# A change to a kernel

A Trainium2 kernel in raw Bass for eight cores. Each change is traced through the code before it is run; then its result is given, and at the end why.

## The inputs

From the reference program:

~~~python
kernel_name = 'mk_seq_preln_d1_jaxref_1024_004a15'
def setup_inputs(seed: int = 0):
    np.random.seed(seed)
    _w = jnp.asarray
    def _L0_attn_setup():
        import jax, jax.numpy as jnp
        import numpy as np
        key = jax.random.key(seed)
        ks = jax.random.split(key, 6)
        B, S, E, N, D = (2, 2048, 1024, 16, 64)
        x = jax.random.normal(ks[0], (B, S, E), dtype=jnp.float32)
        proj_weight = jax.random.normal(ks[1], (E, N, D), dtype=jnp.float32) / jnp.sqrt(float(E))
        attn_weight = jax.random.normal(ks[2], (N, D, D), dtype=jnp.float32) * 0.02
        value_weight = jax.random.normal(ks[3], (N, D, D), dtype=jnp.float32) * 0.02
        lim = 1.0 / np.sqrt(E)
        out_w = jax.random.uniform(ks[4], (E, E), dtype=jnp.float32, minval=-lim, maxval=lim)
        out_b = jax.random.uniform(ks[5], (E,), dtype=jnp.float32, minval=-lim, maxval=lim)
        return {'x': x, 'proj_weight': proj_weight, 'attn_weight': attn_weight, 'value_weight': value_weight, 'out_w': out_w, 'out_b': out_b}
    _L0_attn_in = _L0_attn_setup()
    def _L0_ffn_setup():
        import jax, jax.numpy as jnp
        import numpy as np
        HIDDEN = 1024
        INNER = 4096
        def _weight_quant(w):
            scale = 1.0 / jnp.clip(jnp.mean(jnp.abs(w)), 1e-05)
            wq = jnp.clip(jnp.round(w * scale), -1.0, 1.0) / scale
            return w + jax.lax.stop_gradient(wq - w)
        def _act_quant(x):
            scale = 127.0 / jnp.clip(jnp.max(jnp.abs(x), axis=-1, keepdims=True), 1e-05)
            xq = jnp.clip(jnp.round(x * scale), -128.0, 127.0) / scale
            return x + jax.lax.stop_gradient(xq - x)
        def _bitlinear(x, w):
            return jnp.einsum('bsi,oi->bso', _act_quant(x), _weight_quant(w))
        key = jax.random.key(seed)
        k0, k1, k2, k3 = jax.random.split(key, 4)
        x = jax.random.normal(k0, (4, 2048, HIDDEN), dtype=jnp.float32)
        w_gate = jax.random.normal(k1, (INNER, HIDDEN), dtype=jnp.float32) / np.sqrt(HIDDEN)
        w_up = jax.random.normal(k2, (INNER, HIDDEN), dtype=jnp.float32) / np.sqrt(HIDDEN)
        w_down = jax.random.normal(k3, (HIDDEN, INNER), dtype=jnp.float32) / np.sqrt(INNER)
        return {'x': x, 'w_gate': w_gate, 'w_up': w_up, 'w_down': w_down}
    _L0_ffn_in = _L0_ffn_setup()
    _d = {
        "L0_attn_x": _L0_attn_in["x"],
        "L0_attn_proj_weight": _L0_attn_in["proj_weight"],
        "L0_attn_attn_weight": _L0_attn_in["attn_weight"],
        "L0_attn_value_weight": _L0_attn_in["value_weight"],
        "L0_attn_out_w": _L0_attn_in["out_w"],
        "L0_attn_out_b": _L0_attn_in["out_b"],
        "L0_ffn_w_gate": _L0_ffn_in["w_gate"],
        "L0_ffn_w_up": _L0_ffn_in["w_up"],
        "L0_ffn_w_down": _L0_ffn_in["w_down"],
    }
    _x0 = _d["L0_attn_x"]
    _d["L0_attn_x"] = jax.random.normal(jax.random.fold_in(jax.random.key(seed), 1), (4, 4096, 1024), dtype=_x0.dtype)
    del _x0
    return _d
~~~

## The kernel

This version passes the check below.

~~~python
import numpy as np
import concourse.bass as bass
import concourse.mybir as mybir
from concourse.bass_utils import run_bass_kernel_spmd
from contextlib import ExitStack
F32 = mybir.dt.float32
BF16 = mybir.dt.bfloat16
F8 = mybir.dt.float8e4
ALU = mybir.AluOpType
AFT = mybir.ActivationFunctionType
AX = mybir.AxisListType
M23 = 1.5 * 2.0**23
S, E = 4096, 1024
SEQ = 2048
INNER = 4096
NP = 8
NB = 8
NT = 32
NRC = 32
NBK = 32
NIT = NBK * NRC
NBT = NIT // 2
NTT = SEQ // 128
NIB = INNER // 512
NCH = 24
FIRST = ([("q", 0, k) for k in range(4)] +
         [("ws",), ("v", 0, 0), ("mht",), ("v", 0, 1), ("mhb",), ("v", 0, 2),
          ("mt", 0), ("mb", 0)])
JOB_AFTER = {t: ("v", 0, 3 + t) for t in range(5)}
for _p in range(1, NP):
    _jobs = ([("q", _p, k) for k in range(4)] + [("mt", _p), ("mb", _p)] +
             [("v", _p, k) for k in range(8)])
    for _k, _j in enumerate(_jobs):
        JOB_AFTER[64 * (_p - 1) + 6 + 4 * _k] = _j
JOB_NO = {j: i for i, j in enumerate(FIRST + [JOB_AFTER[t] for t in sorted(JOB_AFTER)])}
def stored_before(s):
    return sum(1 for u in range(s) if u % 8 >= 2 and u % 4 == s % 4)
def tile_after(s):
    if s < 0 or s % 2:
        return None
    r = 4 * (s // 8 + 1) + (s % 8) // 2
    return r if r < NT else None
TR_NO = {("x", 0): 0}
for _i in range(NTT + 1):
    if _i + 1 < NTT:
        TR_NO["x", _i + 1] = len(TR_NO)
    if _i >= 1:
        for _c in range(4):
            TR_NO["g", _i - 1, _c] = len(TR_NO)
def build_program():
    nc = bass.Bass("TRN2", target_bir_lowering=False)
    x_full = nc.dram_tensor("x_full", [S, E], F32, kind="ExternalInput").ap()
    pw_h = nc.dram_tensor("pw", [E, E], F32, kind="ExternalInput").ap()
    awp_h = nc.dram_tensor("awp", [8 * 128, 64], F32, kind="ExternalInput").ap()
    vwp_h = nc.dram_tensor("vwp", [8 * 128, 64], F32, kind="ExternalInput").ap()
    owT_h = nc.dram_tensor("owT", [E, E], F32, kind="ExternalInput").ap()
    ob_h = nc.dram_tensor("ob", [1, E], F32, kind="ExternalInput").ap()
    wgT_h = nc.dram_tensor("wgT", [E, INNER], F32, kind="ExternalInput").ap()
    wuT_h = nc.dram_tensor("wuT", [E, INNER], F32, kind="ExternalInput").ap()
    wdT_h = nc.dram_tensor("wdT", [INNER, E], F32, kind="ExternalInput").ap()
    id32_h = nc.dram_tensor("id32", [128, 128], F32, kind="ExternalInput").ap()
    idbf_h = nc.dram_tensor("idbf", [128, 128], BF16, kind="ExternalInput").ap()
    msk_h = nc.dram_tensor("msk", [8, 16], F32, kind="ExternalInput").ap()
    y_h = nc.dram_tensor("y", [SEQ, E], F32, kind="ExternalOutput").ap()
    h_d = nc.dram_tensor("h_d", [NP, 128, 2, S], BF16, kind="Internal").ap()
    at_d = nc.dram_tensor("at_d", [NTT, 128, NP, 2, 128], BF16, kind="Internal").ap()
    rc_d = nc.dram_tensor("rc_d", [NBK, 2, 512], F32, kind="Internal").ap()
    wgq_h = nc.dram_tensor("wgq", [128, NIB, 8, 512], F8, kind="Internal").ap()
    wuq_h = nc.dram_tensor("wuq", [128, NIB, 8, 512], F8, kind="Internal").ap()
    wdq_h = nc.dram_tensor("wdq", [128, 32, E], F8, kind="Internal").ap()
    def w_chunk(c):
        if c < 8:
            return wgT_h[c * 128:(c + 1) * 128, :]
        if c < 16:
            return wuT_h[(c - 8) * 128:(c - 7) * 128, :]
        if c < 24:
            return wdT_h[(c - 16) * 512:(c - 15) * 512, :].rearrange("(t q) n -> q t n", q=128)
        return owT_h[(c - 24) * 512:(c - 23) * 512, :].rearrange("(t q) n -> q t n", q=128)
    es = ExitStack()
    sem = lambda n: es.enter_context(nc.semaphore(n))
    def alloc(st, n, s, d):
        return st.enter_context(nc.sbuf_tensor(n, s, d))
    def psum(st, n, d=F32, w=512):
        return st.enter_context(nc.psum_tensor(n, [128, w], d))
    id32 = alloc(es, "id32s", [128, 128], F32)
    idb = alloc(es, "idb", [128, 128], BF16)
    ones32 = alloc(es, "ones32", [128, 128], F32)
    onesb = alloc(es, "onesb", [128, 32], BF16)
    msk = alloc(es, "msks", [8, 16], F32)
    eps_t = alloc(es, "eps_t", [128, 1], F32)
    asum = alloc(es, "asum", [128, 48], F32)
    asum3 = alloc(es, "asum3", [128, 3], F32)
    wbar = alloc(es, "wbar", [128, 3], F32)
    sw = alloc(es, "sw", [128, 3], F32)
    m23 = alloc(es, "m23", [128, 2], F32)
    mhp = alloc(es, "mhp", [128, NP, NB], F32)
    mh = alloc(es, "mh", [128, NP], F32)
    mhB = alloc(es, "mhB", [128, 16], F32)
    mx = alloc(es, "mx", [8, 2], F32)
    mrhs = alloc(es, "mrhs", [8, 16], F32)
    mq = alloc(es, "mq", [128, 4], F32)
    bn = alloc(es, "bn", [128, 2, 12], F32)
    mv = alloc(es, "mv", [128, 2, 2], F32)
    sd = alloc(es, "sd", [128, 2], F32)
    rs = alloc(es, "rs", [128, 2], F32)
    cb = alloc(es, "cb", [128, 2, 8], F32)
    t16 = alloc(es, "t16", [128, 16], F32)
    rcp = alloc(es, "rcp", [128, 8], F32)
    at = ExitStack()
    raw = alloc(at, "raw", [128, 2, 4096], F32)
    hb = alloc(at, "hb", [128, 2, 2, S], BF16)
    bd = alloc(at, "bd", [128, 4, NP, 128], BF16)
    hst = alloc(at, "hst", [128, 4, 2, 512], BF16)
    with ExitStack() as p1:
        xa = alloc(p1, "xa", [128, 4, E], F32)
        lnt = alloc(p1, "lnt", [128, 2, E], F32)
        lhi = alloc(p1, "lhi", [128, 2, E], BF16)
        llo = alloc(p1, "llo", [128, 2, E], BF16)
        lnT_hi = alloc(p1, "lnT_hi", [128, 2, 8, 512], BF16)
        lnT_lo = alloc(p1, "lnT_lo", [128, 2, 8, 512], BF16)
        pw_hi = alloc(p1, "pw_hi", [128, 8, E], BF16)
        pw_lo = alloc(p1, "pw_lo", [128, 8, E], BF16)
        bdf = alloc(p1, "bdf", [128, 2, NP, 128], F32)
        pth = [psum(p1, f"pth{i}", BF16, 1024) for i in range(2)]
        ptl = [psum(p1, f"ptl{i}", BF16, 1024) for i in range(2)]
        ph = [psum(p1, f"ph{i}") for i in range(4)]
    with ExitStack() as p2:
        vv = [alloc(p2, "vv0", [128, 2, NRC, 128], BF16)]
        qq = [alloc(p2, "qq0", [128, 2, SEQ], BF16)]
        ow_hi = alloc(p2, "ow_hi", [128, NP, E], BF16)
        ow_lo = alloc(p2, "ow_lo", [128, NP, E], BF16)
        vv.append(alloc(p2, "vv1", [128, 2, NRC, 128], BF16))
        qq.append(alloc(p2, "qq1", [128, 2, SEQ], BF16))
        w32 = alloc(p2, "w32", [128, 4, 1024], F32)
        wlo = alloc(p2, "wlo", [128, 4, 1024], BF16)
        qb = alloc(p2, "qb", [128, 2, 4096], F8)
        sums = alloc(p2, "sums", [128, 512], F32)
        rbc = alloc(p2, "rbc", [128, 512], F32)
        at32 = alloc(p2, "at32", [128, 512], F32)
        ahl = alloc(p2, "ahl", [128, 4, 2, 128], BF16)
        ps = [psum(p2, f"ps{i}") for i in range(4)]
        psm = psum(p2, "psm")
        av1 = psum(p2, "av1")
        av0 = psum(p2, "av0")
        pm = psum(p2, "pm")
    av = [av0, av1]
    at.close()
    ff = ExitStack()
    f_wg = alloc(ff, "f_wg", [128, NIB, 8, 512], F8)
    f_wu = alloc(ff, "f_wu", [128, NIB, 8, 512], F8)
    f_gq = alloc(ff, "f_gq", [128, INNER], BF16)
    f_gT = alloc(ff, "f_gT", [128, INNER], BF16)
    atl = alloc(ff, "atl", [128, 2, NP, 2, 128], BF16)
    xr = alloc(ff, "xr", [128, 2, E], F32)
    obb = alloc(ff, "obb", [128, E], F32)
    f_xT = alloc(ff, "f_xT", [128, 2, E], BF16)
    alloc(ff, "ow_kept", [128, 2, NP, E], BF16)
    xr2 = alloc(ff, "xr2", [128, 2, E], F32)
    f_d = alloc(ff, "f_d", [128, E], F32)
    f_xq = alloc(ff, "f_xq", [128, E], BF16)
    f_sg = alloc(ff, "f_sg", [128, 2, 512], F32)
    f_bn = alloc(ff, "f_bn", [128, 12], F32)
    f_mv = alloc(ff, "f_mv", [128, 2], F32)
    f_c = alloc(ff, "f_c", [128, 8], F32)
    f_sc = alloc(ff, "f_sc", [128, 2, 4], F32)
    f_mx = alloc(ff, "f_mx", [128, 16], F32)
    f_fo = alloc(ff, "f_fo", [128, 2], F32)
    f_gu = alloc(ff, "f_gu", [128, INNER], F32)
    f_wd = alloc(ff, "f_wd", [128, 32, E], F8)
    pf_g = [psum(ff, f"pf_g{i}") for i in range(2)]
    pf_u = [psum(ff, f"pf_u{i}") for i in range(2)]
    pf_t = [psum(ff, f"pf_t{i}", BF16, 1024) for i in range(2)]
    pf_d = [psum(ff, f"pf_d{i}") for i in range(2)]
    ff.close()
    def x_row(i):
        return (xr if i % 4 < 2 else xr2)[:, i % 2, :]
    d_c = sem("d_c"); v_c = sem("v_c"); d_bd = sem("d_bd"); g_bd0 = sem("g_bd0")
    g_bd = sem("g_bd")
    d_xa = [sem(f"d_xa{i}") for i in range(4)]
    d_pw = [sem(f"d_pw{i}") for i in range(8)]
    a_pw = sem("a_pw"); g_pw = sem("g_pw")
    v_var = sem("v_var"); a_std = sem("a_std"); v_ln = sem("v_ln"); a_hi = sem("a_hi")
    v_lo = sem("v_lo"); t_tr = sem("t_tr"); a_ht = sem("a_ht"); v_lt = sem("v_lt")
    t_h = sem("t_h"); a_hh = sem("a_hh"); v_hl = sem("v_hl")
    d_hs = [sem(f"d_hs{i}") for i in range(4)]
    d_raw = [sem("d_raw0"), sem("d_raw1")]; a_wa = sem("a_wa")
    v_as = sem("v_as"); v_mh = sem("v_mh"); t_ms = sem("t_ms"); v_ms = sem("v_ms")
    d_hb = [sem("d_hb0"), sem("d_hb1")]
    t_s = sem("t_s"); a_e = sem("a_e"); v_wl = sem("v_wl"); t_av = sem("t_av")
    v_sm = sem("v_sm"); d_t = sem("d_t"); v_rc = sem("v_rc")
    d_rs = sem("d_rs"); d_rb = sem("d_rb"); v_at = sem("v_at")
    g_ah = sem("g_ah"); d_ah = sem("d_ah")
    a_tq = sem("a_tq"); g_ow = sem("g_ow"); o_wq = [sem("o_wq0"), sem("o_wq1")]
    d_ob = sem("d_ob"); d_x = [sem(f"d_x{i}") for i in range(4)]; g_xb = sem("g_xb")
    d_atl = [sem("d_atl0"), sem("d_atl1")]
    f_op = sem("f_op"); f_x1 = sem("f_x1")
    d_wg = [sem(f"d_wg{i}") for i in range(NIB)]
    d_wu = [sem(f"d_wu{i}") for i in range(NIB)]
    d_wd = [sem(f"d_wd{i}") for i in range(4)]
    f_var = sem("f_var"); f_std = sem("f_std"); f_xqd = sem("f_xqd")
    f_tr = sem("f_tr"); f_te = sem("f_te")
    f_g = sem("f_g"); f_si = sem("f_si"); f_u = sem("f_u"); f_gud = sem("f_gud")
    f_gqd = sem("f_gqd"); f_dn = sem("f_dn"); f_y = sem("f_y")
    d_y = [sem(f"d_y{i}") for i in range(4)]
    job_bank = {("v", 0, 0): psm, ("v", 0, 1): av1, ("v", 0, 2): av0}
    for k in range(4):
        job_bank["q", 0, k] = ps[k]
    pm_before, last = {}, None
    for j in JOB_NO:
        if j not in job_bank:
            pm_before[j] = last
            last = j
    def h_part(s, l):
        if s % 8 < 2:
            return hb[:, s % 8, l, (s // 8) * 512:(s // 8 + 1) * 512]
        return hst[:, s % 4, l, :]
    blk = es.enter_context(nc.Block())
    @blk.sync
    def _(sy):
        def load_x(r):
            if r >= 4:
                sy.wait_ge(v_ln, r - 3)
            sy.dma_start(out=xa[:, r % 4, :],
                         in_=x_full[r * 128:(r + 1) * 128, :]).then_inc(d_xa[r % 4], 16)
        sy.dma_start(out=idb[:], in_=idbf_h).then_inc(d_c, 16)
        for r in range(4):
            load_x(r)
        for o in (0, 512):
            for k in range(8):
                sy.dma_start(out=raw[:, k // 4, (k % 4) * E + o:(k % 4) * E + o + 512],
                             in_=pw_h[k * 128:(k + 1) * 128, o:o + 512]).then_inc(d_pw[k], 16)
        sy.dma_start(out=id32[:], in_=id32_h).then_inc(d_c, 16)
        sy.dma_start(out=msk[:], in_=msk_h).then_inc(d_c, 16)
        sy.wait_ge(g_bd0, 1)
        for k, src in ((0, awp_h), (1, vwp_h)):
            sv = src.rearrange("(p t d) e -> t d p e", p=NP, t=2)
            for t in range(2):
                sy.dma_start(out=bdf[64 * t:64 * t + 64, k, :, 64 * t:64 * t + 64],
                             in_=sv[t]).then_inc(d_bd, 16)
        for s in range(-1, 64):
            if tile_after(s + 1) is not None:
                r = tile_after(s + 1)
                if r == 4:
                    load_x(4)
                    load_x(5)
                if r + 2 < NT:
                    load_x(r + 2)
            if s >= 8 and s % 2 == 0 and (s - 8) // 2 < NCH:
                c = (s - 8) // 2
                if c < 2:
                    sy.wait_ge(a_pw, 16)
                    sy.wait_ge(g_pw, 16)
                else:
                    sy.wait_ge(a_wa, 2 * c - 2)
                sy.dma_start(out=raw[:, c % 2, :], in_=w_chunk(c)).then_inc(d_raw[c % 2], 16)
        def load_hb(p):
            sy.dma_start(out=hb[:, p % 2], in_=h_d[p]).then_inc(d_hb[p % 2], 16)
        def load_raw(c):
            if c < 2:
                sy.wait_ge(a_wa, 48)
            elif c < NCH + 2:
                sy.wait_ge(a_tq, c - 1)
            sy.dma_start(out=raw[:, c % 2, :], in_=w_chunk(c)).then_inc(d_raw[c % 2], 16)
        load_raw(0)
        load_raw(1)
        for n in range(NBK):
            if n == 28:
                sy.wait_ge(g_ow, 2)
                sy.wait_ge(o_wq[0], 16 * NCH // 2)
                sy.wait_ge(o_wq[1], 16 * NCH // 2)
                for ib in range(NIB):
                    sy.dma_start(out=f_wg[:, ib], in_=wgq_h[:, ib]).then_inc(d_wg[ib], 16)
            if n == 29:
                sy.wait_ge(t_s, 2 * 128 * 7)
                sy.wait_ge(t_av, 64 * 7)
                for ib in range(4):
                    sy.dma_start(out=f_wu[:, ib], in_=wuq_h[:, ib]).then_inc(d_wu[ib], 16)
                sy.dma_start(out=obb[:], in_=ob_h.partition_broadcast(128)).then_inc(d_ob, 16)
            if n == 30:
                sy.wait_ge(d_ah, 16 * 29)
                for i in range(2):
                    sy.dma_start(out=x_row(i),
                                 in_=x_full[i * 128:(i + 1) * 128, :]).then_inc(d_x[i], 16)
                    sy.dma_start(out=atl[:, i], in_=at_d[i]).then_inc(d_atl[i], 16)
            sy.wait_ge(v_sm, n + 1)
            for g in range(4):
                sy.dma_start(out=t16[:, 4 * g:4 * g + 4],
                             in_=sums[32 * g:32 * g + 1, :]).then_inc(d_t, 16)
            if n % 4 == 3 and (n + 1) // 4 + 1 < NP:
                p = (n + 1) // 4
                sy.wait_ge(t_s, 2 * 128 * p)
                for k in range(4):
                    sy.wait_ge(d_hs[k], 16 * stored_before(64 + k))
                load_hb(p + 1)
            if n == NBK - 1:
                sy.wait_ge(t_s, 2 * NIT)
                for ib in range(4, NIB):
                    sy.dma_start(out=f_wu[:, ib], in_=wuq_h[:, ib]).then_inc(d_wu[ib], 16)
                sy.wait_ge(t_av, NBT)
                for i in range(2, 4):
                    sy.dma_start(out=x_row(i),
                                 in_=x_full[i * 128:(i + 1) * 128, :]).then_inc(d_x[i], 16)
            sy.wait_ge(v_rc, n + 1)
            if n:
                sy.wait_ge(v_at, n)
            sy.dma_start(out=rc_d[n].rearrange("h (q c) -> q h c", c=4),
                         in_=rcp[:].rearrange("q (h c) -> q h c", h=2)
                         ).then_inc(d_rs, 16)
            sy.wait_ge(d_rs, 16 * (n + 1))
            for hx in range(2):
                sy.dma_start(out=rbc[64 * hx:64 * hx + 64, :],
                             in_=rc_d[n, hx:hx + 1, :].partition_broadcast(64)
                             ).then_inc(d_rb, 16)
            if n + 2 < NCH + 2:
                load_raw(n + 2)
        sy.wait_ge(g_ah, NBK)
        sy.wait_ge(d_ah, 16 * NBK)
        for k in range(4):
            sy.dma_start(out=f_wd[:, 8 * k:8 * (k + 1)],
                         in_=wdq_h[:, 8 * k:8 * (k + 1)]).then_inc(d_wd[k], 16)
        for i in range(2, NTT):
            if i >= 4:
                sy.wait_ge(d_y[i % 4], 16 * (i // 4))
                sy.dma_start(out=x_row(i),
                             in_=x_full[i * 128:(i + 1) * 128, :]).then_inc(d_x[i % 4], 16)
            sy.wait_ge(f_op, 2 * (i - 1))
            sy.dma_start(out=atl[:, i % 2], in_=at_d[i]).then_inc(d_atl[i % 2], 16)
    @blk.gpsimd
    def _(gp):
        gp.memset(bdf[:], 0.0)
        gp.drain().then_inc(g_bd0, 1)
        for u in range(16):
            k, o = u % 8, (u // 8) * 512
            gp.wait_ge(a_pw, u + 1)
            gp.tensor_tensor(pw_lo[:, k, o:o + 512],
                             raw[:, k // 4, (k % 4) * E + o:(k % 4) * E + o + 512],
                             pw_hi[:, k, o:o + 512], ALU.subtract).then_inc(g_pw, 1)
        gp.wait_ge(d_bd, 64)
        for k in range(2):
            gp.tensor_copy(bd[:, 2 * k], bdf[:, k])
        gp.drain()
        for k in range(2):
            gp.tensor_tensor(bd[:, 2 * k + 1], bdf[:, k], bd[:, 2 * k], ALU.subtract)
        gp.drain().then_inc(g_bd, 1)
        for s in range(64):
            b, p = s // 8, s % 8
            if p < 2:
                continue
            gp.wait_ge(v_hl, s + 1)
            gp.dma_start(out=h_d[p, :, :, b * 512:(b + 1) * 512],
                         in_=hst[:, s % 4]).then_inc(d_hs[s % 4], 16)
        def store_ternary(c):
            m, k = c // 8, c % 2
            gp.wait_ge(a_tq, c + 1)
            if c < 16:
                dst = (wgq_h, wuq_h)[m][:, :, c % 8, :]
                gp.dma_start(out=dst, in_=qb[:, k, :].rearrange("q (b n) -> q b n", n=512)
                             ).then_inc(o_wq[k], 16)
            else:
                t0 = 4 * (c - 16)
                gp.dma_start(out=wdq_h[:, t0:t0 + 4, :],
                             in_=qb[:, k, :].rearrange("q (b n) -> q b n", n=E)
                             ).then_inc(o_wq[k], 16)
        def split_ow(c):
            k, t0 = c % 2, 4 * (c - NCH)
            gp.wait_ge(d_raw[k], 16 * (NCH // 2 + c // 2 + 1))
            buf = raw[:, k, :].rearrange("q (t n) -> q t n", n=E)
            for t in range(4):
                for e in (0, 512):
                    gp.tensor_copy(ow_hi[:, t0 + t, e:e + 512], buf[:, t, e:e + 512])
                    gp.drain()
                    gp.tensor_tensor(ow_lo[:, t0 + t, e:e + 512], buf[:, t, e:e + 512],
                                     ow_hi[:, t0 + t, e:e + 512], ALU.subtract)
            gp.drain().then_inc(g_ow, 1)
        def x_bias(i):
            gp.wait_ge(d_x[i % 4], 16 * (i // 4 + 1))
            gp.tensor_tensor(x_row(i), x_row(i), obb[:], ALU.add).then_inc(g_xb, 1)
        for n in range(NBK):
            p, sc = n // 4, n % 4
            if n < NCH:
                store_ternary(n)
            elif n < NCH + 2:
                split_ow(n)
            if n == NBK - 1:
                gp.wait_ge(d_ob, 16)
                x_bias(0)
                x_bias(1)
            gp.wait_ge(v_at, n + 1)
            if n:
                gp.wait_ge(d_ah, 16 * n)
            a32 = at32[:].rearrange("q (t c) -> q t c", c=128)
            gp.tensor_copy(ahl[:, :, 0, :], a32)
            gp.drain()
            gp.tensor_tensor(ahl[:, :, 1, :], a32, ahl[:, :, 0, :], ALU.subtract)
            gp.drain().then_inc(g_ah, 1)
            gp.dma_start(out=at_d[4 * sc:4 * sc + 4, :, p].rearrange("t q l c -> q t (l c)"),
                         in_=ahl[:].rearrange("q t l c -> q t (l c)")
                         ).then_inc(d_ah, 16)
        x_bias(2)
        x_bias(3)
        for i in range(NTT):
            gp.wait_ge(f_y, 2 * (i + 1))
            gp.dma_start(out=y_h[i * 128:(i + 1) * 128, :],
                         in_=x_row(i)).then_inc(d_y[i % 4], 16)
            if i + 4 < NTT:
                x_bias(i + 4)
        for k in range(4):
            gp.wait_ge(d_y[k], 16 * 4)
    @blk.tensor
    def _(te):
        def transpose_tile(r):
            k = r % 2
            te.wait_ge(v_lo, r + 1)
            if r >= 2:
                te.wait_ge(a_ht, r - 1)
                te.wait_ge(v_lt, r - 1)
            for c in range(8):
                te.transpose(pth[k][:, c * 128:(c + 1) * 128],
                             lhi[:, k, c * 128:(c + 1) * 128], idb[:])
            for c in range(8):
                mm = te.transpose(ptl[k][:, c * 128:(c + 1) * 128],
                                  llo[:, k, c * 128:(c + 1) * 128], idb[:])
            mm.then_inc(t_tr, 1)
        def job(kind, p=0, k=0):
            j = (kind, p, k)[:{"q": 3, "v": 3, "mt": 2, "mb": 2}.get(kind, 1)]
            if j not in job_bank:
                if pm_before[j] is not None:
                    te.wait_ge(v_ms, JOB_NO[pm_before[j]] + 1)
            elif kind == "q":
                te.wait_ge(a_ht, NT)
                te.wait_ge(v_lt, NT)
            out = job_bank.get(j, pm)
            h = hb[:, p % 2]
            if kind == "q":
                if p == 0:
                    te.wait_ge(g_bd, 1)
                    te.wait_ge(v_hl, 57)
                elif k == 0 and p >= 2:
                    te.wait_ge(d_hb[p % 2], 16 * (p // 2))
                for i, (al, hl) in enumerate(((0, 0), (0, 1), (1, 0))):
                    mm = te.matmul(out[:], bd[:, al, p, :], h[:, hl, k * 512:(k + 1) * 512],
                                   start=(i == 0), stop=(i == 2))
            elif kind == "v":
                for c in range(4):
                    rc = 4 * k + c
                    for i, (hl, vl) in enumerate(((0, 2), (0, 3), (1, 2))):
                        mm = te.matmul(out[:, c * 128:(c + 1) * 128],
                                       h[:, hl, rc * 128:(rc + 1) * 128], bd[:, vl, p, :],
                                       start=(i == 0), stop=(i == 2))
            elif kind == "mt":
                te.wait_ge(v_ms, JOB_NO["q", p, 3] + 1)
                mm = te.transpose(pm[0:4, 0:128], mq[:], id32[:])
            elif kind == "mb":
                mm = te.matmul(pm[:, 0:8], ones32[0:4, :], mrhs[0:4, 0:8],
                               start=True, stop=True)
            elif kind == "ws":
                te.wait_ge(v_as, 1)
                mm = te.matmul(pm[:, 0:3], ones32[:], asum3[:], start=True, stop=True)
            elif kind == "mht":
                te.wait_ge(v_mh, 1)
                mm = te.transpose(pm[0:8, 0:128], mh[:], id32[:])
            else:
                mm = te.matmul(pm[:, 0:16], ones32[0:8, :], mrhs[:], start=True, stop=True)
            mm.then_inc(t_ms, 1)
        te.wait_ge(d_c, 48)
        for r in range(4):
            transpose_tile(r)
        for s in range(64):
            b, p = s // 8, s % 8
            if p == 0:
                te.wait_ge(a_ht, 4 * b + 4)
                te.wait_ge(v_lt, 4 * b + 4)
            if s >= 4:
                te.wait_ge(v_hl, s - 3)
            for j, (w, l) in enumerate(((pw_hi, lnT_hi), (pw_hi, lnT_lo), (pw_lo, lnT_hi))):
                for c in range(8):
                    if s == 0 and j == 0:
                        te.wait_ge(a_pw, c + 1)
                    if s == 0 and j == 2:
                        te.wait_ge(g_pw, c + 1)
                    if s == 4 and j == 0 and c == 0:
                        te.wait_ge(g_pw, 16)
                    mm = te.matmul(ph[s % 4][:], w[:, c, p * 128:(p + 1) * 128],
                                   l[:, b % 2, c, :], start=(j == 0 and c == 0),
                                   stop=(j == 2 and c == 7))
            mm.then_inc(t_h, 1)
            if tile_after(s) is not None:
                transpose_tile(tile_after(s))
            if 57 <= s < 61:
                job("q", 0, s - 57)
        te.wait_ge(v_hl, 64)
        for j in FIRST[4:]:
            job(*j)
        def scores(it):
            p, sc, rc = it // 128, (it // 32) % 4, it % 32
            if it % 128 == 0:
                te.wait_ge(v_ms, JOB_NO["v", p, 7 if p else 2] + 1)
            if it >= 2:
                te.wait_ge(a_e, 2 * (it - 1))
            h, q = hb[:, p % 2], qq[p % 2]
            for j, (hl, ql) in enumerate(((0, 0), (0, 1), (1, 0))):
                for hx in range(2):
                    mm = te.matmul(ps[2 * (it % 2) + hx][:],
                                   h[64 * hx:64 * hx + 64, hl, rc * 128:(rc + 1) * 128],
                                   q[64 * hx:64 * hx + 64, ql, sc * 512:(sc + 1) * 512],
                                   start=(j == 0), stop=(j == 2), tile_position=(64 * hx, 0))
                    if j == 2:
                        mm.then_inc(t_s, 1)
        w16 = w32.bitcast(BF16)
        def value(it, w, vl, first=False, last=False):
            n, rc, v = it // 32, it % 32, vv[(it // 128) % 2]
            for hx in range(2):
                te.matmul(av[n % 2][64 * hx:64 * hx + 64, :], v[:, vl, rc, 64 * hx:64 * hx + 64],
                          w[hx], start=(first and rc == 0), stop=(last and rc == 31),
                          tile_position=(0, 64 * hx))
        def batch(t):
            n, its = t // 16, (2 * t, 2 * t + 1)
            whi = [[w16[:, it % 4, 1024 * hx + 1:1024 * (hx + 1):2] for hx in range(2)]
                   for it in its]
            wl = [[wlo[:, it % 4, 512 * hx:512 * (hx + 1)] for hx in range(2)] for it in its]
            if t % 16 == 0 and n >= 2:
                te.wait_ge(v_at, n - 1)
            if 6 <= t < 16 and t % 2 == 0:
                te.wait_ge(v_ms, JOB_NO["v", 0, t // 2] + 1)
            for i, it in enumerate(its):
                te.wait_ge(a_e, 2 * it + 2)
                value(it, whi[i], 0, first=True)
                value(it, whi[i], 1)
            for i, it in enumerate(its):
                te.wait_ge(v_wl, it + 1)
                value(it, wl[i], 0, last=True)
            if t % 16 == 0 and n:
                te.wait_ge(v_sm, n)
            for i, it in enumerate(its):
                for g, w in enumerate((whi[i][0], wl[i][0], whi[i][1], wl[i][1])):
                    mm = te.matmul(psm[32 * g:32 * g + 32, :], onesb[:], w,
                                   start=(it % 32 == 0), stop=(it % 32 == 31),
                                   tile_position=(0, 32 * g))
            mm.then_inc(t_av, 1)
        scores(0)
        scores(1)
        for t in range(NBT):
            if t + 1 < NBT:
                scores(2 * t + 2)
                scores(2 * t + 3)
            batch(t)
            if t in JOB_AFTER:
                job(*JOB_AFTER[t])
        def out_proj(i):
            te.wait_ge(d_atl[i % 2], 16 * (i // 2 + 1))
            for eh in range(2):
                if i == 0:
                    te.wait_ge(v_at, NBK - 1)
                    te.wait_ge(v_ms, len(JOB_NO))
                    te.wait_ge(g_ow, 2)
                else:
                    te.wait_ge(f_x1, 2 * (i - 1) + eh + 1)
                    if i >= 3:
                        te.wait_ge(f_y, 2 * (i - 3) + eh + 1)
                for j, (al, o) in enumerate(((0, ow_hi), (0, ow_lo), (1, ow_hi))):
                    for p in range(NP):
                        mm = te.matmul(pf_d[eh][:], atl[:, i % 2, p, al, :],
                                       o[:, p, eh * 512:(eh + 1) * 512],
                                       start=(j == 0 and p == 0), stop=(j == 2 and p == 7))
                mm.then_inc(f_op, 1)
        def x_transpose(i):
            k = TR_NO["x", i]
            te.wait_ge(f_xqd, i + 1)
            if k >= 2:
                te.wait_ge(f_te, k - 1)
            else:
                te.wait_ge(v_sm, NBK)
                te.wait_ge(v_at, NBK)
            for c in range(8):
                mm = te.transpose(pf_t[k % 2][:, c * 128:(c + 1) * 128],
                                  f_xq[:, c * 128:(c + 1) * 128], idb[:])
            mm.then_inc(f_tr, 1)
        out_proj(0)
        for i in range(NTT + 1):
            if i + 1 < NTT:
                out_proj(i + 1)
            if i == 0:
                x_transpose(0)
            if i < NTT:
                te.wait_ge(f_te, TR_NO["x", i] + 1)
                for ib in range(NIB):
                    n = i * NIB + ib
                    if i == 0:
                        te.wait_ge(d_wg[ib], 16)
                    if n >= 2:
                        te.wait_ge(f_si, n - 1)
                    for c in range(8):
                        mm = te.matmul(pf_g[n % 2][:], f_xT[:, i % 2, c * 128:(c + 1) * 128],
                                       f_wg[:, ib, c], start=(c == 0), stop=(c == 7))
                    mm.then_inc(f_g, 1)
                    if i == 0:
                        te.wait_ge(d_wu[ib], 16)
                    if n >= 2:
                        te.wait_ge(f_gud, n - 1)
                    for c in range(8):
                        mm = te.matmul(pf_u[n % 2][:], f_xT[:, i % 2, c * 128:(c + 1) * 128],
                                       f_wu[:, ib, c], start=(c == 0), stop=(c == 7))
                    mm.then_inc(f_u, 1)
            if i + 1 < NTT:
                x_transpose(i + 1)
            if i >= 1:
                j = i - 1
                for c in range(4):
                    k = TR_NO["g", j, c]
                    te.wait_ge(f_gqd, 4 * j + c + 1)
                    te.wait_ge(f_te, k - 1)
                    for ic in range(8):
                        o = c * 1024 + ic * 128
                        mm = te.transpose(pf_t[k % 2][:, ic * 128:(ic + 1) * 128],
                                          f_gq[:, o:o + 128], idb[:])
                    mm.then_inc(f_tr, 1)
                for eh in range(2):
                    te.wait_ge(f_x1, 2 * min(j + 2, NTT - 1) + eh + 1)
                    if j:
                        te.wait_ge(f_y, 2 * (j - 1) + eh + 1)
                    for ic in range(32):
                        if eh == 0 and ic % 8 == 0:
                            te.wait_ge(f_te, TR_NO["g", j, ic // 8] + 1)
                            if j == 0:
                                te.wait_ge(d_wd[ic // 8], 16)
                        mm = te.matmul(pf_d[eh][:], f_gT[:, ic * 128:(ic + 1) * 128],
                                       f_wd[:, ic, eh * 512:(eh + 1) * 512],
                                       start=(ic == 0), stop=(ic == 31))
                    mm.then_inc(f_dn, 1)
    @blk.scalar
    def _(ac):
        def split_pw(u):
            k, o = u % 8, (u // 8) * 512
            ac.wait_ge(d_pw[k], 16 * (u // 8 + 1))
            ac.copy(pw_hi[:, k, o:o + 512],
                    raw[:, k // 4, (k % 4) * E + o:(k % 4) * E + o + 512]).then_inc(a_pw, 1)
        def std_hi(r):
            k = r % 2
            ac.wait_ge(v_var, r + 1)
            ac.activation(sd[:, k:k + 1], mv[:, k, 1:2], AFT.Sqrt, bias=eps_t[:, 0:1],
                          scale=1.0).then_inc(a_std, 1)
            ac.wait_ge(v_ln, r + 1)
            if r >= 2:
                ac.wait_ge(t_tr, r - 1)
            ac.copy(lhi[:, k, :], lnt[:, k, :]).then_inc(a_hi, 1)
        def tile_hi(r):
            b, t = r // 4, r % 4
            ac.wait_ge(t_tr, r + 1)
            ac.copy(lnT_hi[:, b % 2, :, t * 128:(t + 1) * 128],
                    pth[r % 2][:].rearrange("q (c n) -> q c n", n=128)).then_inc(a_ht, 1)
        ac.wait_ge(v_c, 1)
        for r in range(4):
            std_hi(r)
            if r:
                tile_hi(r - 1)
        tile_hi(3)
        for u in range(16):
            split_pw(u)
        for s in range(-1, 64):
            if tile_after(s + 1) is not None:
                std_hi(tile_after(s + 1))
            if s < 0:
                continue
            ac.wait_ge(t_h, s + 1)
            if s % 8 >= 2 and stored_before(s):
                ac.wait_ge(d_hs[s % 4], 16 * stored_before(s))
            ac.copy(h_part(s, 0), ph[s % 4][:]).then_inc(a_hh, 1)
            if tile_after(s) is not None:
                tile_hi(tile_after(s))
            if 12 <= s < 60:
                u = s - 12
                c, o = u // 2, (u % 2) * 2048
                ac.wait_ge(d_raw[c % 2], 16 * (c // 2 + 1))
                buf = raw[:, c % 2, o:o + 2048]
                ac.activation(buf, buf, AFT.Abs, accum_out=asum[:, u:u + 1]).then_inc(a_wa, 1)
        for it in range(NIT):
            p, sc = it // 128, (it // 32) % 4
            for hx in range(2):
                if it % 128 == 0 and hx == 0:
                    ac.wait_ge(v_ms, JOB_NO["mb", p] + 1)
                ac.wait_ge(t_s, 2 * it + hx + 1)
                if it >= 4:
                    ac.wait_ge(t_av, it // 2 - 1)
                ac.activation(w32[:, it % 4, 512 * hx:512 * (hx + 1)],
                              ps[2 * (it % 2) + hx][:], AFT.Exp,
                              bias=cb[:, p % 2, 2 * sc + hx:2 * sc + hx + 1],
                              scale=1.0 / 64).then_inc(a_e, 1)
            if it % 4 == 3 and it // 32 < NCH:
                c, u = it // 32, (it % 32) // 4
                buf = raw[:, c % 2, (u % 4) * 1024:(u % 4 + 1) * 1024]
                if u == 0:
                    ac.wait_ge(d_raw[c % 2], 16 * (NCH // 2 + c // 2 + 1))
                if u < 4:
                    ac.activation(buf, buf, AFT.Identity, bias=m23[:, 0:1],
                                  scale=sw[:, c // 8:c // 8 + 1])
                    if u == 3:
                        ac.drain()
                else:
                    if u == 4 and c >= 2:
                        ac.wait_ge(o_wq[c % 2], 16 * (c // 2))
                    ac.activation(qb[:, c % 2, (u - 4) * 1024:(u - 3) * 1024], buf, AFT.Sign,
                                  bias=m23[:, 1:2], scale=1.0, saturate=False)
                    if u == 7:
                        ac.drain().then_inc(a_tq, 1)
        def std(i):
            ac.wait_ge(f_var, i + 1)
            ac.activation(f_c[:, 0:1], f_mv[:, 1:2], AFT.Sqrt, bias=eps_t[:, 0:1],
                          scale=1.0).then_inc(f_std, 1)
        def x_evac(i):
            k = TR_NO["x", i]
            ac.wait_ge(f_tr, k + 1)
            if i >= 2:
                ac.wait_ge(f_u, (i - 1) * NIB)
            ac.copy(f_xT[:, i % 2, :], pf_t[k % 2][:]).then_inc(f_te, 1)
        std(0)
        x_evac(0)
        for i in range(NTT + 1):
            if i < NTT:
                for ib in range(NIB):
                    n = i * NIB + ib
                    ac.wait_ge(f_g, n + 1)
                    if n >= 2:
                        ac.wait_ge(f_gud, n - 1)
                    ac.activation(f_sg[:, n % 2, :], pf_g[n % 2][:], AFT.Silu,
                                  scale=f_sc[:, i % 2, 0:1]).then_inc(f_si, 1)
                    if ib == 1 and i + 1 < NTT:
                        std(i + 1)
            if i + 1 < NTT:
                x_evac(i + 1)
            if i >= 1:
                j = i - 1
                for c in range(4):
                    k = TR_NO["g", j, c]
                    ac.wait_ge(f_tr, k + 1)
                    if j:
                        ac.wait_ge(f_dn, 2 * j)
                    ac.copy(f_gT[:, c * 1024:(c + 1) * 1024], pf_t[k % 2][:]).then_inc(f_te, 1)
    @blk.vector
    def _(v):
        v.memset(eps_t[:], 1e-5)
        v.memset(m23[:, 0:1], M23)
        v.memset(m23[:, 1:2], -M23)
        v.memset(onesb[:], 1.0)
        v.memset(ones32[:], 1.0)
        v.drain().then_inc(v_c, 1)
        def norm(r):
            k = r % 2
            v.wait_ge(d_xa[r % 4], 16 * (r // 4 + 1))
            v.bn_stats(bn[:, k, 0:6], xa[:, r % 4, 0:512])
            v.bn_stats(bn[:, k, 6:12], xa[:, r % 4, 512:1024])
            v.drain()
            v.bn_aggr(mv[:, k, :], bn[:, k, :])
            v.drain().then_inc(v_var, 1)
            v.wait_ge(a_std, r + 1)
            v.reciprocal(rs[:, k:k + 1], sd[:, k:k + 1])
            v.drain()
            if r >= 2:
                v.wait_ge(a_hi, r - 1)
            v.tensor_scalar(lnt[:, k, :], xa[:, r % 4, :], mv[:, k, 0:1], rs[:, k:k + 1],
                            ALU.subtract, ALU.mult)
            v.drain().then_inc(v_ln, 1)
        def norm_lo(r):
            k = r % 2
            v.wait_ge(a_hi, r + 1)
            if r >= 2:
                v.wait_ge(t_tr, r - 1)
            v.tensor_tensor(llo[:, k, :], lnt[:, k, :], lhi[:, k, :],
                            ALU.subtract).then_inc(v_lo, 1)
        def tile_lo(r):
            b, t = r // 4, r % 4
            v.wait_ge(t_tr, r + 1)
            v.tensor_copy(lnT_lo[:, b % 2, :, t * 128:(t + 1) * 128],
                          ptl[r % 2][:].rearrange("q (c n) -> q c n", n=128)).then_inc(v_lt, 1)
        def maxima(np_):
            v.reduce_max(mx[0:np_, :], pm[0:np_, 0:128].rearrange("q (t d) -> q t d", t=2),
                         axis=AX.X)
            v.drain()
            mr = mrhs[0:np_, 0:2 * np_].rearrange("q (j t) -> q t j", t=2)
            mk = msk[0:np_, 0:2 * np_].rearrange("q (j t) -> q t j", t=2)
            for t in range(2):
                v.tensor_scalar(mr[:, t, :], mk[:, t, :], mx[0:np_, t:t + 1], None, ALU.mult)
        def job(kind, p=0, k=0):
            j = (kind, p, k)[:{"q": 3, "v": 3, "mt": 2, "mb": 2}.get(kind, 1)]
            v.wait_ge(t_ms, JOB_NO[j] + 1)
            bank = job_bank.get(j, pm)
            if kind == "v":
                src = bank[:].rearrange("q (c n) -> q c n", n=128)
                hi = vv[p % 2][:, 0, 4 * k:4 * k + 4, :]
                v.tensor_copy(hi, src)
                v.drain()
                v.tensor_tensor(vv[p % 2][:, 1, 4 * k:4 * k + 4, :], src, hi, ALU.subtract)
            elif kind == "q":
                hi = qq[p % 2][:, 0, k * 512:(k + 1) * 512]
                v.tensor_copy(hi, bank[:])
                v.reduce_max(mq[:, k:k + 1], bank[:], axis=AX.X, apply_absolute_value=True)
                v.drain()
                v.tensor_tensor(qq[p % 2][:, 1, k * 512:(k + 1) * 512], bank[:], hi,
                                ALU.subtract)
            elif kind == "mt":
                maxima(4)
            elif kind == "mb":
                src = pm[:, 0:8].rearrange("q (j t) -> q t j", t=2)
                to = cb[:, p % 2, :].rearrange("q (j t) -> q t j", t=2)
                for t in range(2):
                    v.tensor_scalar(to[:, t, :], src[:, t, :],
                                    mhB[:, 2 * p + t:2 * p + t + 1], None, ALU.mult)
            elif kind == "ws":
                v.tensor_scalar(wbar[:], pm[:, 0:3], 1.0 / (E * INNER), 1e-5,
                                ALU.mult, ALU.max)
                v.drain()
                v.reciprocal(sw[:], wbar[:])
            elif kind == "mht":
                maxima(8)
            else:
                v.tensor_scalar(mhB[:], pm[:, 0:16], -1.01, None, ALU.mult)
            v.drain().then_inc(v_ms, 1)
        for r in range(4):
            norm(r)
            norm_lo(r)
            if r:
                tile_lo(r - 1)
        tile_lo(3)
        for s in range(-1, 64):
            r = tile_after(s + 1)
            if r is not None:
                norm(r)
            if s >= 0:
                b, p = s // 8, s % 8
                v.wait_ge(a_hh, s + 1)
                v.reduce_max(mhp[:, p, b:b + 1], h_part(s, 0), axis=AX.X,
                             apply_absolute_value=True)
                v.tensor_tensor(h_part(s, 1), ph[s % 4][:], h_part(s, 0),
                                ALU.subtract).then_inc(v_hl, 1)
            if r is not None:
                norm_lo(r)
            if tile_after(s) is not None:
                tile_lo(tile_after(s))
            if 58 <= s < 62:
                job("q", 0, s - 58)
        v.wait_ge(a_wa, 48)
        v.reduce_sum(asum3[:], asum[:].rearrange("q (m c) -> q m c", m=3), axis=AX.X)
        v.drain().then_inc(v_as, 1)
        v.reduce_max(mh[:], mhp[:], axis=AX.X)
        v.drain().then_inc(v_mh, 1)
        for j in FIRST[4:]:
            job(*j)
        w16 = w32.bitcast(BF16)
        def low(it):
            k = it % 4
            v.wait_ge(a_e, 2 * it + 2)
            if it >= 4:
                v.wait_ge(t_av, it // 2 - 1)
            v.tensor_tensor(wlo[:, k, :], w32[:, k, :], w16[:, k, 1::2],
                            ALU.subtract).then_inc(v_wl, 1)
        def sums_out(n):
            v.wait_ge(t_av, 16 * n + 16)
            v.tensor_copy(sums[:], psm[:]).then_inc(v_sm, 1)
        def recips(n):
            v.wait_ge(d_t, 64 * (n + 1))
            tv = t16[:].rearrange("q (h l c) -> q h l c", h=2, l=2)
            rv = rcp[:].rearrange("q (h c) -> q h c", h=2)
            v.tensor_tensor(rv, tv[:, :, 0, :], tv[:, :, 1, :], ALU.add)
            v.drain()
            v.reciprocal(rcp[:], rcp[:])
            v.drain().then_inc(v_rc, 1)
        def normed(n):
            v.wait_ge(d_rb, 32 * (n + 1))
            if n:
                v.wait_ge(g_ah, n)
            v.tensor_tensor(at32[:], av[n % 2][:], rbc[:],
                            ALU.mult).then_inc(v_at, 1)
        for t in range(NBT):
            n, bt = t // 16, t % 16
            low(2 * t)
            low(2 * t + 1)
            if n and bt == 0:
                sums_out(n - 1)
            if n and bt == 3:
                recips(n - 1)
            if n and bt == 7:
                normed(n - 1)
            if t - 1 in JOB_AFTER:
                job(*JOB_AFTER[t - 1])
        def x_one(i):
            v.wait_ge(g_xb, i + 1)
            for eh in range(2):
                v.wait_ge(f_op, 2 * i + eh + 1)
                xd = x_row(i)[:, eh * 512:(eh + 1) * 512]
                v.tensor_tensor(xd, xd, pf_d[eh][:], ALU.add).then_inc(f_x1, 1)
            v.drain()
        def stats(i):
            if i:
                v.wait_ge(f_std, i)
            xt = x_row(i)
            v.bn_stats(f_bn[:, 0:6], xt[:, 0:512])
            v.bn_stats(f_bn[:, 6:12], xt[:, 512:1024])
            v.drain()
            v.bn_aggr(f_mv[:], f_bn[:])
            v.drain().then_inc(f_var, 1)
            v.tensor_scalar(f_d[:], xt, f_mv[:, 0:1], None, ALU.subtract)
            v.drain()
            v.reduce_max(f_c[:, 1:2], f_d[:], axis=AX.X, apply_absolute_value=True)
        def quant_rows(i):
            k = i % 2
            v.wait_ge(f_std, i + 1)
            v.reciprocal(f_c[:, 2:3], f_c[:, 0:1])
            v.drain()
            v.tensor_scalar(f_c[:, 3:4], f_c[:, 1:2], f_c[:, 2:3], 1e-5, ALU.mult, ALU.max)
            v.drain()
            v.tensor_scalar(f_sc[:, k, 0:1], f_c[:, 3:4], wbar[:, 0:1], 1.0 / 127,
                            ALU.mult, ALU.mult)
            v.tensor_scalar(f_sc[:, k, 1:2], f_c[:, 3:4], wbar[:, 1:2], 1.0 / 127,
                            ALU.mult, ALU.mult)
            v.reciprocal(f_c[:, 4:5], f_c[:, 3:4])
            v.drain()
            v.tensor_scalar(f_c[:, 5:6], f_c[:, 4:5], f_c[:, 2:3], 127.0, ALU.mult, ALU.mult)
            v.drain()
            v.tensor_scalar(f_d[:], f_d[:], f_c[:, 5:6], M23, ALU.mult, ALU.add)
            v.drain()
            if i:
                v.wait_ge(f_tr, TR_NO["x", i - 1] + 1)
            v.tensor_scalar(f_xq[:], f_d[:], -M23, None, ALU.add).then_inc(f_xqd, 1)
        def result(j):
            for eh in range(2):
                v.wait_ge(f_dn, 2 * j + eh + 1)
                xd = x_row(j)[:, eh * 512:(eh + 1) * 512]
                v.scalar_tensor_tensor(xd, pf_d[eh][:], f_fo[:, j % 2:j % 2 + 1], xd,
                                       ALU.mult, ALU.add).then_inc(f_y, 1)
        sums_out(NBK - 1)
        recips(NBK - 1)
        x_one(0)
        stats(0)
        normed(NBK - 1)
        quant_rows(0)
        for i in range(NTT):
            if i >= 2:
                result(i - 2)
            if i + 1 < NTT:
                x_one(i + 1)
            for ib in range(NIB):
                n = i * NIB + ib
                gu = f_gu[:, ib * 512:(ib + 1) * 512]
                v.wait_ge(f_u, n + 1)
                v.wait_ge(f_si, n + 1)
                v.tensor_tensor(gu, f_sg[:, n % 2, :], pf_u[n % 2][:],
                                ALU.mult).then_inc(f_gud, 1)
                v.drain()
                v.reduce_max(f_mx[:, ib:ib + 1], gu, axis=AX.X, apply_absolute_value=True)
                if ib == 0 and i + 1 < NTT:
                    stats(i + 1)
                if ib == 2 and i + 1 < NTT:
                    quant_rows(i + 1)
            v.drain()
            k = i % 2
            v.reduce_max(f_mx[:, 8:9], f_mx[:, 0:8], axis=AX.X)
            v.drain()
            v.tensor_scalar(f_mx[:, 9:10], f_mx[:, 8:9], f_sc[:, k, 1:2], 1e-5,
                            ALU.mult, ALU.max)
            v.drain()
            v.reciprocal(f_mx[:, 10:11], f_mx[:, 9:10])
            v.tensor_scalar(f_fo[:, k:k + 1], f_mx[:, 9:10], wbar[:, 2:3], 1.0 / 127,
                            ALU.mult, ALU.mult)
            v.drain()
            v.tensor_scalar(f_mx[:, 11:12], f_mx[:, 10:11], f_sc[:, k, 1:2], 127.0,
                            ALU.mult, ALU.mult)
            v.drain()
            for c in range(4):
                gc = f_gu[:, c * 1024:(c + 1) * 1024]
                v.tensor_scalar(gc, gc, f_mx[:, 11:12], M23, ALU.mult, ALU.add)
                v.drain()
                if i:
                    v.wait_ge(f_tr, TR_NO["g", i - 1, c] + 1)
                v.tensor_scalar(f_gq[:, c * 1024:(c + 1) * 1024], gc, -M23, None,
                                ALU.add).then_inc(f_gqd, 1)
        result(NTT - 2)
        result(NTT - 1)
    es.close()
    return nc
def kernel(L0_attn_x, L0_attn_proj_weight, L0_attn_attn_weight,
           L0_attn_value_weight, L0_attn_out_w, L0_attn_out_b,
           L0_ffn_w_gate, L0_ffn_w_up, L0_ffn_w_down):
    import ml_dtypes
    x = np.asarray(L0_attn_x, np.float32)
    pw = np.ascontiguousarray(np.asarray(L0_attn_proj_weight, np.float32)
                              .reshape(E, E))
    aw = np.ascontiguousarray(np.asarray(L0_attn_attn_weight, np.float32)
                              .reshape(8 * 128, 64))
    vw = np.ascontiguousarray(np.asarray(L0_attn_value_weight, np.float32)
                              .reshape(8 * 128, 64))
    owT = np.ascontiguousarray(np.asarray(L0_attn_out_w, np.float32).T)
    ob = np.ascontiguousarray(np.asarray(L0_attn_out_b, np.float32)
                              .reshape(1, E))
    wgT = np.ascontiguousarray(np.asarray(L0_ffn_w_gate, np.float32).T)
    wuT = np.ascontiguousarray(np.asarray(L0_ffn_w_up, np.float32).T)
    wdT = np.ascontiguousarray(np.asarray(L0_ffn_w_down, np.float32).T)
    id32 = np.eye(128, dtype=np.float32)
    idbf = np.eye(128, dtype=ml_dtypes.bfloat16)
    msk = np.ascontiguousarray(np.repeat(np.eye(8, dtype=np.float32), 2, axis=1))
    nc = build_program()
    in_maps = []
    for c in range(8):
        b, sh = c // 2, c % 2
        xr = np.ascontiguousarray(np.roll(x[b], -2048 * sh, axis=0))
        in_maps.append(dict(x_full=xr, pw=pw, awp=aw, vwp=vw, owT=owT, ob=ob,
                            wgT=wgT, wuT=wuT, wdT=wdT, id32=id32, idbf=idbf, msk=msk))
    res = run_bass_kernel_spmd(nc, in_maps, core_ids=list(range(8)))
    y = np.empty((4, S, E), np.float32)
    for c in range(8):
        b, sh = c // 2, c % 2
        y[b, 2048 * sh:2048 * (sh + 1), :] = res.results[c]["y"]
    return y
~~~

## The check

Each version is built for the chip and then run in the instruction-level simulator with its race detector on. The run must end, and the outputs must be finite and agree with the reference within bounds. A version can fail by a data race, a semaphore race, a deadlock, NaN or inf, wrong values, a read of memory that it has not written, or a refusal by the build. The simulator fills memory that was never written with NaN and refuses most reads of bytes that still belong to an earlier tile.

## Change 1, to the kernel above

~~~diff
--- before.py
+++ after.py
@@ -174,7 +174,7 @@
     ff.close()
     def x_row(i):
         return (xr if i % 4 < 2 else xr2)[:, i % 2, :]
-    d_c = sem("d_c"); v_c = sem("v_c"); d_bd = sem("d_bd"); g_bd0 = sem("g_bd0")
+    d_id = sem("d_id"); d_c = sem("d_c"); v_c = sem("v_c"); d_bd = sem("d_bd"); g_bd0 = sem("g_bd0")
     g_bd = sem("g_bd")
     d_xa = [sem(f"d_xa{i}") for i in range(4)]
     d_pw = [sem(f"d_pw{i}") for i in range(8)]
@@ -222,7 +222,7 @@
                 sy.wait_ge(v_ln, r - 3)
             sy.dma_start(out=xa[:, r % 4, :],
                          in_=x_full[r * 128:(r + 1) * 128, :]).then_inc(d_xa[r % 4], 16)
-        sy.dma_start(out=idb[:], in_=idbf_h).then_inc(d_c, 16)
+        sy.dma_start(out=idb[:], in_=idbf_h).then_inc(d_id, 16)
         for r in range(4):
             load_x(r)
         for o in (0, 512):
@@ -462,7 +462,7 @@
             else:
                 mm = te.matmul(pm[:, 0:16], ones32[0:8, :], mrhs[:], start=True, stop=True)
             mm.then_inc(t_ms, 1)
-        te.wait_ge(d_c, 48)
+        te.wait_ge(d_id, 16)
         for r in range(4):
             transpose_tile(r)
         for s in range(64):
@@ -489,6 +489,7 @@
             if 57 <= s < 61:
                 job("q", 0, s - 57)
         te.wait_ge(v_hl, 64)
+        te.wait_ge(d_c, 32)
         for j in FIRST[4:]:
             job(*j)
         def scores(it):
~~~

### Trace

1. The hunks in order.
 - Hunk 1 declares a new semaphore `d_id` beside `d_c`.
 - Hunk 2 moves the increment of the `idb` load from `d_c` to `d_id`.
 - Hunk 3 replaces TensorE's opening `te.wait_ge(d_c, 48)` by `te.wait_ge(d_id, 16)`.
 - Hunk 4 adds `te.wait_ge(d_c, 32)` after `te.wait_ge(v_hl, 64)`, before `FIRST[4:]`. The buffers concerned are `idb`, `id32` and `msk`; no shape or bank changes.

2. Semaphore supply. The declarations come to 105 before the change: 37 through `a_wa`, 69 through `f_x1`, 105 with `d_y`. One more is 106. The build has room for that.

3. Values on the two semaphores. `d_id` has one increment, 16, from the `idb` load, and one wait, for 16. `d_c` keeps two increments, `id32` and `msk`, total 32, and its one wait asks for 32. Can a partial set of completions satisfy either? The skill's DMA page says that only the full increment means all the data landed, and that DMAs sharing a semaphore are unsafe at intermediate counts. Both waits ask for the whole total that the semaphore ever reaches, so no other mix of increments meets them. No clear exists.

4. Readers of `idb`. The first is `transpose_tile(0)`: `te.transpose(pth[k]..., lhi..., idb[:])`. It stands directly behind `te.wait_ge(d_id, 16)` on the same queue. The later readers are the `ptl` transposes, tiles up to r=31, `x_transpose` and the `f_gq` transposes. All are TensorE, later in program order, and a wait on the sequencer holds back everything after it. Nobody writes `idb` again.

5. Readers of `id32`. Only two lines name it: job "mt", `te.transpose(pm[0:4, 0:128], mq[:], id32[:])`, and job "mht", `mh[:], id32[:]`. Does any run before the new wait? In the s loop `job("q", 0, s - 57)` runs at s=57..60. Kind "q" reads `bd` and `h` only. `FIRST` has the four q jobs at indices 0 to 3, then "ws" at 4, "mht" at 6 and "mt" at 12, so `FIRST[4:]` begins after the wait. For p≥1 "mt" comes through `JOB_AFTER` inside the batch loop, later still. Every read is covered.

6. Reader of `msk`. It is VectorE, in `maxima`, and VectorE has no wait on `d_c` of its own. What orders it? `job` begins with `v.wait_ge(t_ms, JOB_NO[j] + 1)`. For "mht" that is 7, met only when TensorE's mht transpose increments, which follows `te.wait_ge(d_c, 32)`. Could seven increments arrive without it? The q jobs give at most 4 before the wait, and the rest are issued after it. So the chain DMA, `d_c`, TensorE, `t_ms`, VectorE holds. "mt" asks for a higher count, 13 for p=0.

7. What else the removed 48-wait may have held. TensorE now starts once `idb` landed, so tiles 0 to 3 can run while `pw` is still loading. Tile 0 waits `v_lo` 1; tile 2 also waits `a_ht` 1 and `v_lt` 1 before refilling `pth[0]` and `ptl[0]`. At s=0, the first `pw_hi` matmuls wait `a_pw` c+1 and the `pw_lo` ones `g_pw` c+1; at s=4 the second halves wait `g_pw` 16, and ACT splits all 16 pieces before each corresponding `g_pw`. The `lnT` reads wait `a_ht` and `v_lt` 4. TensorE reads neither `raw` nor `xa`. `bd` waits `g_bd` 1. `ones32` is first read by "ws", after `v_as`, which VectorE raises after its memsets and drain. No data relied on the late start.

8. Can the new wait block? SP issues `id32` and `msk` before its first wait, `sy.wait_ge(g_bd0, 1)`; `load_x(0..3)` has none because r<4. Those two DMAs depend on nobody, so `d_c` reaches 32 whatever TensorE does. `d_id` likewise. There is also no cycle through ACT: its `std_hi`/`tile_hi` for tiles 0 to 3 precede `split_pw`, and TensorE now serves those tiles without needing `pw`.

9. Lifetimes. `id32`, `idb` and `msk` are in `es`, closed only at the end, so no phase buffer shares their bytes.

10. Weighing. The riskiest access is the `msk` read on VectorE, guarded only transitively; `te.wait_ge(d_c, 32)` before `FIRST[4:]` together with `v.wait_ge(t_ms, JOB_NO[j] + 1)` closes it. No fault was found on any schedule, so the forecast is that the version passes, with transposes starting earlier.

Verdict before the run: it passes the check (chance of passing: 96 in 100).

### Result

The version failed with a semaphore race.

~~~text
SemaphoreRace: Activation (I-29190) waits for semaphore $110 d_pw0 >= 16, which can be met by SP (I-51) (incremented it to 16) and also by SP (I-59) (incremented it to 32): on hardware the wait may pass after either.
~~~

## Trying a fix

SP adds 16 to each `d_pw[k]` twice: for `o` = 0 and again for `o` = 512. The message concerns `d_pw0`: ACT's `split_pw(0)` wants 16, yet both DMAs may be in flight, spread over engines with no mutual order, so increments of the second can fill the count. `id32` and `msk` are issued after all 16 `pw` loads. TensorE's old `d_c` 48, passed on through `t_tr` 4 to `tile_hi(3)`, made ACT reach its first wait after those loads. Hunk 3, with `te.wait_ge(d_id, 16)`, removed that order. Each half needs its own count. The same slip covers all eight `d_pw`. A semaphore per piece mends them and keeps the early start; waiting for 32 would hold first halves for second ones.

~~~diff
--- before.py
+++ after.py
@@ -178,5 +178,5 @@
     g_bd = sem("g_bd")
     d_xa = [sem(f"d_xa{i}") for i in range(4)]
-    d_pw = [sem(f"d_pw{i}") for i in range(8)]
+    d_pw = [sem(f"d_pw{i}") for i in range(16)]
     a_pw = sem("a_pw"); g_pw = sem("g_pw")
     v_var = sem("v_var"); a_std = sem("a_std"); v_ln = sem("v_ln"); a_hi = sem("a_hi")
@@ -229,5 +229,6 @@
             for k in range(8):
                 sy.dma_start(out=raw[:, k // 4, (k % 4) * E + o:(k % 4) * E + o + 512],
-                             in_=pw_h[k * 128:(k + 1) * 128, o:o + 512]).then_inc(d_pw[k], 16)
+                             in_=pw_h[k * 128:(k + 1) * 128, o:o + 512]
+                             ).then_inc(d_pw[k + 8 * (o // 512)], 16)
         sy.dma_start(out=id32[:], in_=id32_h).then_inc(d_c, 16)
         sy.dma_start(out=msk[:], in_=msk_h).then_inc(d_c, 16)
@@ -633,5 +634,5 @@
         def split_pw(u):
             k, o = u % 8, (u // 8) * 512
-            ac.wait_ge(d_pw[k], 16 * (u // 8 + 1))
+            ac.wait_ge(d_pw[u], 16)
             ac.copy(pw_hi[:, k, o:o + 512],
                     raw[:, k // 4, (k % 4) * E + o:(k % 4) * E + o + 512]).then_inc(a_pw, 1)
~~~

Each of the 16 `d_pw` semaphores gets one increment of 16 and one wait for 16, and index `k + 8 * (o // 512)` equals the `u` that reads the same piece. The semaphores rise from 106 to 114. Reuse of `raw` still waits for `a_pw` 16 and `g_pw` 16. The `d_xa` reloads follow `v_ln`, `d_bd` and `d_c` are awaited at their totals, so a second fault behind this one is unlikely. Chance of passing: 94 in 100.

The patched version passed the check.

The pass confirms that one semaphore per `pw` piece cures the race, with hunk 3's early start kept; the patched version was not run on a chip. No wait is added, and nothing is given up except eight more semaphores. The run does not prove hunk 4 or the new `d_id` alone, since the hunks were tested together. The code shows no other place to mend.

## Why change 1 failed

The rule is on the Trainium skill's DMA page: with two DMAs in flight on one semaphore, the later one's early engine completions can fill the count.

Before the change the chain also held on a chip: every `pw` load and `id32` have 128 partitions, and that page says each engine's increment lands after its earlier writes. Without it, ACT could split stale `raw` on a chip (not run).

The trace in hindsight. Step 7 went wrong: "No data relied on the late start." It listed what TensorE reads itself and the counts on `a_pw` and `g_pw`, but not the waits on `d_pw` beneath them. Step 8 came close, noting that `std_hi`/`tile_hi` precede `split_pw`, but asked only about a cycle. Step 3 cited the right rule about shared semaphores and applied it only to `d_id` and `d_c`. Step 10 then called the `msk` read the riskiest access, when the unsafe one was ACT's read of `raw` in `split_pw`.

The loop `for o in (0, 512)` ending in `.then_inc(d_pw[k], 16)`, beside the wait for `16 * (u // 8 + 1)`, showed two unseparated increments. Following `tile_hi(3)` back to the removed wait would have shown that only `d_c` 48 stood in front.

Step 6 also miscounts: in `FIRST`, "mt" for p=0 has index 10 and needs 11, and step 5's index 12 is wrong alike. Its conclusion stands. The semaphore count of 106 is right; the patched version has 114.

To carry over. When a wait on a DMA total is narrowed, follow every engine downstream of it and check each semaphore that two in-flight DMAs increment: the old wait may have been what put both completions before a wait for the first count.
